# A change to a kernel

A Trainium2 kernel in raw Bass. Each change is traced through the code before it is run; then its result is given, and at the end why.

## The kernel

This version passes the check below. Parts that the changes do not touch are left out, as marked.

~~~python
from contextlib import ExitStack
import concourse.bass as bass
from concourse import mybir
F32 = mybir.dt.float32
F32R = mybir.dt.float32r
U32 = mybir.dt.uint32
I32 = mybir.dt.int32
BF16 = mybir.dt.bfloat16
ALU = mybir.AluOpType
ACT = mybir.ActivationFunctionType
AX = mybir.AxisListType
P = 128
MASKED = -float(2**100)
EPS = 1e-5
class At:
# ... lines 16 to 20 left out
    def count(self, each, more=0):
        return self.quad * (4 * each) + (self.phase * each + more)
# ... lines 23 to 26 left out
def moe_attention(nc, x, ctx, mask, maskT, Wq, bq, Wk, bk, Wv, bv, Wo, bo, Wr, W1, b12, W2, out):
    S, B, D = x.shape
    KL = ctx.shape[2]
    E, _, HID = W1.shape
    H, DH = 16, 8
    G, J = 4, 4
    R = 32
    MHI, BLO, BHI, MSK, USED = 24, 26, 27, 31, 28
    NCH = B // 2
    HC = HID // P
    TB = 512
    NTOK = B * S
    TN = TB // P
    NT = (2 * NTOK + E * (TB - 1)) // TB
    REGION = NTOK + TB
# ... lines 42 to 48 stand in the diff
    N2 = 2 * S
    K2 = 2 * KL
    KW = 256
    with ExitStack() as st:
        sb = lambda name, shape, dt=F32: st.enter_context(nc.sbuf_tensor(name, shape, dt))
        sem = lambda name: st.enter_context(nc.semaphore(name))
# ... lines 55 to 59 left out
        rows = [sb(f"rows{k}", [P, 2, 2, ROW]) for k in range(4)]
        ctxr = [sb(f"ctxr{k}", [P, KW]) for k in range(4)]
        xch, xcl = (sb(f"xcT{k}", [P, 2, N2 + KW], F32R) for k in "hl")
        xcTh, xcTl = ([x[:, k] for k in range(2)] for x in (xch, xcl))
        part = [sb(f"part{k}", [P, 2 * N2], F32R) for k in range(2)]
        qs = [sb(f"qs{k}", [P, 2, G, S], F32R) for k in range(2)]
        ks = [sb(f"ks{k}", [P, G, K2], F32R) for k in range(3)]
        qb = [sb(f"qb{k}", [P, 2, G, J, S], F32R) for k in range(2)]
        kb = [sb(f"kb{k}", [P, G, J, K2], F32R) for k in range(2)]
# ... lines 69 to 77 left out
        on = sb("on", [P, H, DH])
# ... lines 79 to 119 left out
        before = sb("before", [P, E], BF16)
        tri = sb("tri", [P, P], BF16)
        trif = sb("trif", [P, P])
        ones = sb("ones", [P, P], BF16)
        eidx = sb("eidx", [P, E])
        region = sb("region", [P, E])
# ... lines 126 to 130 left out
        zrows = sb("zrows", [P, TN, ROW])
        warm = sb("warm", [1, 1])
        thr = sb("thr", [1, E, NTOK // TB])
        over = sb("over", [1, E, NTOK // TB])
        fill = sb("fill", [1, E])
        cum = sb("cum", [1, E])
        gap = sb("gap", [1, E])
        tix = sb("tix", [1, NT, E])
        past = sb("past", [1, NT, E])
        jump = sb("jump", [1, NT, E + 1])
        tile_e = sb("tile_e", [1, NT])
        tile_r = sb("tile_r", [1, NT])
        tab_e = sb("tab_e", [1, NT], I32)
        tab_r = sb("tab_r", [1, NT], I32)
# ... lines 145 to 155 stand in the diff
        hid = sb("hid", [P, 2, HID])
        btile = [sb(f"btile{k}", [P, HC + 1]) for k in range(4)]
        idt = [sb(f"idt{k}", [P, TN], I32) for k in range(4)]
        sht = [sb(f"sht{k}", [P, TN]) for k in range(4)]
        flat = lambda t, spec: t[:].rearrange(f"{spec} -> p ({spec[2:]})")
        zeros = flat(pt_all[NP - 1], "p j q")
        kflat = [flat(kb[k], "p g j n") for k in range(2)]
        qflat = flat(qb[1], "p b g j q")
        wtile = [w.rearrange("p (k w n) -> p k w n", k=2, w=2) for w in
                 (kflat[0][:, 0:4 * HID], kflat[1][:, 0:4 * HID], qflat[:, 0:4 * HID], qflat[:, 4 * HID:8 * HID])]
        xTh, xTl = ([kflat[k][:, 4 * HID + i * TB:4 * HID + (i + 1) * TB] for k in range(2)] for i in range(2))
# ... lines 167 to 173 stand in the diff
        ybuf = flat(qb[1], "p b g j q").bitcast(F32).rearrange("p (k r d) -> p k r d", k=NY, r=2 * TN)
        yin = [ybuf[:, k] for k in range(NY)]
        bank = [st.enter_context(nc.psum_tensor(f"bank{k}", [P, 512], F32)) for k in range(8)]
        wide = bank[0:3]
        scores = bank[3:5]
        heads = bank[5]
        small = bank[6:8]
# ... lines 181 to 183 left out
        kb0_zero, kb1_zero, qb0_zero, qb1_zero = (
            sem(k) for k in ("kb0_zero", "kb1_zero", "qb0_zero", "qb1_zero"))
# ... lines 186 to 199 left out
        mx_done, nm_full, nm_split = sem("mx_done"), sem("nm_full"), sem("nm_split")
# ... lines 201 to 203 left out
        x2t_full, x2t_taken, rl_full, rl_taken = sem("x2t_full"), sem("x2t_taken"), sem("rl_full"), sem("rl_taken")
# ... lines 205 to 207 left out
        pos_full, pos_taken, before_done, placed_done, posf_done, pos_done, kept = (
            sem(k) for k in ("pos_full", "pos_taken", "before_done", "placed_done", "posf_done", "pos_done", "kept"))
# ... lines 210 to 212 left out
        cnt_full, tables, tail_done, early_full, early_read, early, led = (
            sem(k) for k in ("cnt_full", "tables", "tail_done", "early_full", "early_read", "early", "led"))
        x_tile, w_tile, b_tile, y_out = four("x_tile"), four("w_tile"), four("b_tile"), four("y_out")
        xt_full, xt_hi, xt_lo, id_done = (sem(k) for k in ("xt_full", "xt_hi", "xt_lo", "id_done"))
        h_full, h_hi, h_val, h_lo = sem("h_full"), sem("h_hi"), sem("h_val"), sem("h_lo")
        yt_full, yt_taken, yr_full, yr_taken = sem("yt_full"), sem("yt_taken"), sem("yr_full"), sem("yr_taken")
        y_in, fin_a, fin_b = [sem(f"y_in{k}") for k in range(4)], sem("fin_a"), sem("fin_b")
        xd = nc.dram_tensor("xd", (SPARE + TB, ROW), F32, kind="Internal").ap()
        yd = nc.dram_tensor("yd", (2 * NTOK, D), F32, kind="Internal").ap()
        wd = nc.dram_tensor("wd", (E, P, 4 * HID), F32R, kind="Internal").ap()
        maskd = nc.dram_tensor("maskd", (B, KL), F32R, kind="Internal").ap()
# ... lines 224 to 227 left out
        def x_rows(f):
            return xfirst[f.count(1)] if f.count(1) < HEAD else xrow[f.phase]
# ... lines 230 to 243 left out
        UNITS = (("TO0", -1), ("B0", 1), ("B1", 1), ("B2", 1), ("TX", 2), ("B3", 1), ("B4", 1), ("PO0", -1), ("TO1", -1), ("B5", 1), ("B6", 1), ("B7", 1), ("PO1", -1), ("XR", -2), ("RT", -3), ("M", 1), ("K0", 3), ("TH0", 0), ("LG", -2), ("K1", 3), ("Q0", 2), ("V", 2), ("Q1", 2), ("TH1", 0))
# ... lines 245 to 248 left out
        def drained(name, c):
            return {"XR": bank[6], "LG": bank[6], "RT": bank[7]}.get(name) if turn_of(name, c) >= NCH * len(UNITS) else None
        def bank_of(name, c):
            return drained(name, c) or pool[turn_of(name, c) % len(pool)]
        def emptied(name, c):
            kind = name.rstrip("0123456789")
            i = int(name[len(kind):] or 0)
# ... lines 256 to 262 stand in the diff
            while turn > -8 * len(UNITS):
                u, o = UNITS[turn % len(UNITS)]
                if live(turn // len(UNITS) + o) and bank_of(u, turn // len(UNITS) + o) is bank_of(name, c):
                    return emptied(u, turn // len(UNITS) + o)
                turn -= step
# ... lines 268 to 285 left out
        def _(sp):
# ... lines 287 to 294 left out
            for k, b in enumerate((bq, bk)):
                sp.dma_start(bqk[:, k, :], b.rearrange("(a n) -> a n", a=1).to_broadcast([P, D])).then_inc(bias_in, 16)
# ... lines 297 to 307 left out
            sp.dma_start(bob[:, :], bo.rearrange("(a n) -> a n", a=1).to_broadcast([P, D])).then_inc(w_in2, 16)
# ... lines 309 to 318 left out
            def copy_q(c, j):
                if not live(c):
                    return
                if j == 0:
# ... lines 323 to 325 left out
                    else:
                        sp.wait_ge((qb0_zero, qb1_zero)[c], 1)
                sp.dma_start(qb[c % 2][R * j:R * j + USED].rearrange("p b g j q -> p (b g) j q")[:, :, j, :].bitcast(F32),
                             qs[c % 2][R * j:R * j + USED].rearrange("p b g q -> p (b g) q").bitcast(F32)).then_inc(qblk[c % 2], 16)
            def copy_k(c, j):
                if not live(c):
                    return
                if j == 0:
# ... lines 334 to 338 left out
                    else:
                        sp.wait_ge(kb1_zero, 1)
                sp.dma_start(kb[c % 2][R * j:R * j + USED, :, j, :].bitcast(F32),
                             ks[c % 3][R * j:R * j + USED].bitcast(F32)).then_inc(kblk[c % 2], 16)
            def copy_mask(c):
# ... lines 344 to 347 left out
                else:
# ... lines 349 to 351 left out
                    else:
                        sp.wait_ge(kb1_zero, 1)
                sp.dma_start(kb[c % 2][MSK:MSK + 1].rearrange("a g j n -> a (g j) n").bitcast(F32),
                             maskd.bitcast(F32)[2 * c:2 * c + 2, :].rearrange("(a g b) k -> a g (b k)", a=1, g=1).to_broadcast([1, G * J, K2])).then_inc(mask_row[c % 2], 16)
            def copy_maxima(c):
                if not live(c):
                    return
                sp.wait_ge(nm_split, 2 * c + 2)
# ... lines 360 to 362 left out
            def save_weights(m):
                u = split_unit(m - 1)
                if u is not None:
                    sp.wait_ge(w_lower, u + 1)
                    sp.dma_start(wd[u // 4].rearrange("p (k w n) -> p k w n", k=2, w=2)[:, :, u // 2 % 2, u % 2 * HH:(u % 2 + 1) * HH].bitcast(F32),
                                 wsp[:, :, u % 2, :].bitcast(F32)).then_inc(wsave[u % 2], 16)
# ... lines 369 to 374 left out
            def slot(n):
                if n == 0:
                    sp.wait_ge(zrow_done, 2)
                    sp.dma_start(xd[SPARE:SPARE + TB, :].rearrange("(p n) w -> p n w", p=P), zrows[:, :, :]).then_inc(spare_done, 16)
# ... lines 379 to 396 left out
            def expert(t):
                return sp.value_load(tab_e[0:1, bass.ds(t.count(1), 1)], min_val=0, max_val=E - 1)
            def load_weights_of(f, e):
                sp.dma_start(wtile[f.phase].rearrange("p k w n -> p (k w n)").bitcast(F32),
                             wd.bitcast(F32)[bass.ds(e, 1)].rearrange("a p f -> (a p) f")).then_inc(w_tile[f.phase], 16)
            def load_biases(f, e):
                sp.dma_start(btile[f.phase][:, :], bsb[:, bass.ds(e, 1), :].rearrange("p a c -> p (a c)")).then_inc(b_tile[f.phase], 16)
            def load_rows(f):
                row = sp.value_load(tab_r[0:1, bass.ds(f.count(1), 1)], min_val=0, max_val=SPARE)
                sp.dma_start(x_rows(f), xd[bass.ds(row, TB), :].rearrange("(p n) w -> p n w", p=P)).then_inc(x_tile[f.phase], 16)
            def load_expert(f):
                e = expert(f)
                load_weights_of(f, e)
                load_biases(f, e)
# ... lines 411 to 423 stand in the diff
                    for k in range(4):
                        sp.wait_ge(scat[k], 64 * (CUT + 1) // 4)
# ... lines 426 to 444 stand in the diff
                    row = sp.value_load(tab_r[0:1, bass.ds(f.count(1), 1)], min_val=0, max_val=SPARE)
                    sp.wait_ge(xt_full, f.count(1, -3))
                    sp.wait_ge(id_done, f.count(1, -3))
                    sp.dma_start(x_rows(f), xd[bass.ds(row, TB), :].rearrange("(p n) w -> p n w", p=P)).then_inc(x_tile[f.phase], 16)
                    sp.wait_ge(yt_full, f.count(1, -3))
                    load_weights_of(f, e)
                    sp.wait_ge(yt_taken, f.count(1, -3))
                    load_biases(f, e)
# ... lines 453 to 456 left out
            def load_y(k, q):
                sp.dma_start(yin[k], yd.rearrange("(t r) d -> t r d", t=P)[:, bass.ds(q * 2 * TN, 2 * TN), :]).then_inc(y_in[k], 16)
# ... lines 459 to 465 left out
        def _(pool):
# ... lines 467 to 469 left out
            g.affine_select(out=ident[:, :], in_=ident[:, :], compare_op=ALU.not_equal, fill=1.0, base=0,
                            pattern=[[-1, P]], channel_multiplier=1).then_inc(ident_done, 1)
# ... lines 472 to 481 left out
            def fill():
                g.memset(trif[:, :], 1.0).then_inc(kept, 1)
                pool.wait_ge(kept, 1)
                g.affine_select(out=trif[:, :], in_=trif[:, :], compare_op=ALU.is_gt, fill=0.0, base=0,
                                pattern=[[1, P]], channel_multiplier=-1).then_inc(kept, 1)
                g.memset(zrows[:, :, :], 0.0).then_inc(zrow_done, 1)
                pool.wait_ge(zrow_done, 1)
                g.memset(zrows[:, :, D:D + 1].bitcast(I32), NOWHERE).then_inc(zrow_done, 1)
                for k in range(4):
                    g.memset(rows[k][:, :, :, D:ROW], 0.0).then_inc(kept, 1)
                g.iota(eidx[:, :], [[1, E]], base=0, channel_multiplier=0, allow_small_or_imprecise_dtypes=True).then_inc(kept, 1)
                g.iota(region[:, :], [[REGION, E]], base=0, channel_multiplier=0, allow_small_or_imprecise_dtypes=True).then_inc(kept, 1)
# ... lines 494 to 500 stand in the diff
                pool.wait_ge(lnx_done, c + 1)
                for b in range(2):
                    xb = xres[:, 2 * c + b:2 * c + b + 1, :]
                    last = g.tensor_tensor(xb, xb, bob[:, :].rearrange("p (a d) -> p a d", a=1), ALU.add)
                last.then_inc(xbo_done, 1)
# ... lines 506 to 511 left out
                if live(c) and n >= 0:
                    bias_chunk(c)
            def scatter(c, k):
                if not live(c):
                    return
                if k == 0:
# ... lines 518 to 525 stand in the diff
            def root(m):
                if -3 < m <= NCH:
                    pool.wait_ge(ln_chain, 7 * m + 24)
                    g.tensor_tensor(ys[0][:, :], ve[:, :], minus_half[:, :], ALU.pow).then_inc(root_done, 1)
            def upper_ctx(c):
# ... lines 531 to 537 left out
                g.tensor_scalar(xcTh[c % 2][:, N2:N2 + KW], ctxr[c % 4][:, :], 1.0, 0.0, ALU.mult, ALU.add).then_inc(hi_done, 1)
            def lower_ctx(c):
# ... lines 540 to 542 left out
                g.tensor_tensor(xcTl[c % 2][:, N2:N2 + KW], ctxr[c % 4][:, :], xcTh[c % 2][:, N2:N2 + KW], ALU.subtract).then_inc(hl_done, 1)
            def mask_pair(c):
# ... lines 545 to 550 left out
                g.tensor_scalar(mpair[c % 2][:, :], mcol[:, 2 * c:2 * c + 2], 1.0, 0.0, ALU.mult, ALU.add).then_inc(mcol_set, 1)
            def upper_weights(m):
                u = split_unit(m)
                if u is not None:
# ... lines 555 to 557 left out
                    g.tensor_scalar(wsp[:, 0, u % 2, :], hid[:, u % 2, 0:HH], 1.0, 0.0, ALU.mult, ALU.add).then_inc(w_upper, 1)
            def lower_weights(m):
                u = split_unit(m)
                if u is not None:
                    pool.wait_ge(w_upper, u + 1)
                    g.tensor_tensor(wsp[:, 1, u % 2, :], hid[:, u % 2, 0:HH], wsp[:, 0, u % 2, :], ALU.subtract).then_inc(w_lower, 1)
            def second_rows(c):
# ... lines 565 to 567 left out
                if c == 0:
                    pool.wait_ge(kept, 13)
# ... lines 570 to 572 left out
                g.tensor_scalar(rw[:, :, 1, 0:D], rw[:, :, 0, 0:D], 1.0, 0.0, ALU.mult, ALU.add).then_inc(rows2, 1)
                g.tensor_scalar(rw[:, :, :, D:D + 1].bitcast(I32).rearrange("p b k a -> p (b k a)"), idf[:, :], 1.0, 0.0, ALU.mult, ALU.add).then_inc(rows2, 1)
            def next_ids(c):
# ... lines 576 to 578 left out
                g.tensor_scalar(idf[:, :], idf[:, :], 1.0, 4.0, ALU.mult, ALU.add).then_inc(rows2, 1)
# ... lines 580 to 612 left out
            def keep_places(t, n, d):
                f = t + d
                pool.wait_ge(x_tile[f.phase], f.turns(16))
# ... lines 616 to 634 left out
        def _(dve):
            v = nc.vector
            chain = [0]
            def link(ins):
                chain[0] += 1
                ins.then_inc(dve_chain, 1)
                dve.wait_ge(dve_chain, chain[0])
            def put(ins):
                chain[0] += 1
                ins.then_inc(dve_chain, 1)
# ... lines 645 to 707 left out
                v.tensor_scalar(negm[c % 2][0:J * G * 2, :], bank_of("M", c)[0:J * G * 2, 0:S], -1.0, None, ALU.mult).then_inc(nm_split, 1)
# ... lines 709 to 712 left out
                v.scalar_tensor_tensor(negm[c % 2][J * G * 2:2 * J * G * 2, :], bank_of("M", c)[0:J * G * 2, 0:S], -1.0, negm[c % 2][0:J * G * 2, :],
                                       ALU.mult, ALU.subtract).then_inc(nm_split, 1)
# ... lines 715 to 740 left out
            def variance(m):
# ... lines 742 to 744 left out
                v.tensor_scalar(ve[:, :], mv[:, :, 1], EPS, None, ALU.add).then_inc(ln_chain, 1)
            def newton_square(m):
# ... lines 747 to 749 left out
                v.tensor_tensor(yy[:, :], ys[0][:, :], ys[0][:, :], ALU.mult).then_inc(ln_chain, 1)
            def newton_times(m):
# ... lines 752 to 754 left out
                v.scalar_tensor_tensor(vyy[:, :], yy[:, :], -0.5, ve[:, :], ALU.mult, ALU.mult).then_inc(ln_chain, 1)
            def newton_root(m):
# ... lines 757 to 763 left out
                v.scalar_tensor_tensor(ys[1][:, :], vyy[:, :], 1.5, ys[0][:, :], ALU.add, ALU.mult).then_inc(ln_chain, 1)
            def newton_shift(m):
# ... lines 766 to 768 left out
                v.scalar_tensor_tensor(shift[:, :], mv[:, :, 0], -1.0, ys[1][:, :], ALU.mult, ALU.mult).then_inc(ln_chain, 1)
# ... lines 770 to 777 left out
            def router_index(c):
# ... lines 779 to 784 left out
                last.then_inc(rl_taken, 1)
            def router_less(c):
# ... lines 787 to 791 left out
                v.tensor_tensor(topd[:], top[:], top[:, :, 0:1].to_broadcast([P, 2, E]), ALU.subtract).then_inc(top_sub, 1)
            def picks(c):
                if not live(c):
                    return
                dve.wait_ge(rl_taken, c + 1)
                v.tensor_copy(pick[:, :].rearrange("p (b k) -> p b k", b=2), tidx[:, :, 0:2]).then_inc(picked, 1)
            def router_sum(c):
# ... lines 799 to 801 left out
                v.tensor_reduce(tsum[:, :], tope[:], op=ALU.add, axis=AX.X).then_inc(summed, 1)
# ... lines 803 to 807 left out
            def one_hot(c):
# ... lines 809 to 813 left out
                for b in range(2):
                    last = v.tensor_tensor(hot[:, b], pick[:, 2 * b:2 * b + 2].rearrange("p (k a) -> p k a", a=1).to_broadcast([P, 2, E]),
                                           eidx[:].rearrange("p (a e) -> p a e", a=1).to_broadcast([P, 2, E]), ALU.is_equal)
                last.then_inc(hot_done, 1)
            def router_weights(c):
# ... lines 819 to 823 left out
                v.tensor_tensor(rows[c % 4][:, :, :, D + 1], tope[:, :, 0:2],
                                tinv[:].rearrange("p (b a) -> p b a", a=1).to_broadcast([P, 2, 2]),
                                ALU.mult).then_inc(routed, 1)
            def take_count(c):
# ... lines 828 to 832 left out
                v.tensor_tensor(taken[:], hot[:, :, 0, :], hot[:, :, 1, :], ALU.add).then_inc(counted, 1)
            def take_sum(c):
                if not live(c):
                    return
                dve.wait_ge(counted, c + 1)
                if c:
                    dve.wait_ge(before_done, c)
                v.tensor_tensor(taken2[:, :], taken[:, 0, :], taken[:, 1, :], ALU.add).then_inc(summed2, 1)
# ... lines 841 to 855 stand in the diff
                if not live(c):
                    return
                dve.wait_ge(pos_full, c + 1)
                v.tensor_tensor(place[:], bank_of("RT", c)[:, 0:2 * E].rearrange("p (b e) -> p b e", b=2),
                                region[:].rearrange("p (a e) -> p a e", a=1).to_broadcast([P, 2, E]), ALU.add).then_inc(pos_taken, 1)
                dve.wait_ge(summed2, c + 1)
                v.tensor_tensor(before[:, :], before[:, :], taken2[:, :], ALU.add).then_inc(before_done, 1)
                if c == CUT:
                    early_places()
            def places_of(c):
                if not live(c):
                    return
                dve.wait_ge(pos_taken, c + 1)
                for b in range(2):
                    last = v.tensor_tensor(placed[:, 2 * b:2 * b + 2, :], hot[:, b, :, :],
                                           place[:, b:b + 1, :].to_broadcast([P, 2, E]), ALU.mult)
                last.then_inc(placed_done, 1)
            def position(c):
                if not live(c):
                    return
                dve.wait_ge(placed_done, c + 1)
                v.tensor_reduce(posf[:, :], placed[:], op=ALU.add, axis=AX.X).then_inc(posf_done, 1)
            def position_int(c):
                if not live(c):
                    return
                dve.wait_ge(posf_done, c + 1)
                if c >= 4:
                    dve.wait_ge(scat[c % 4], 64 * (c // 4))
                v.tensor_copy(posi[c % 4][:, :], posf[:, :]).then_inc(pos_done, 1)
            v.memset(wst[1][:], 0.0).then_inc(wst_zero, 1)
            put(v.memset(mv[:], 1.0))
# ... lines 887 to 909 left out
            v.tensor_scalar(ve[:, :], mv[:, :, 1], EPS, None, ALU.add).then_inc(ln_chain, 1)
            dve.wait_ge(root_done, 1)
            v.tensor_tensor(yy[:, :], ys[0][:, :], ys[0][:, :], ALU.mult).then_inc(ln_chain, 1)
            dve.wait_ge(ln_chain, 4)
            v.scalar_tensor_tensor(vyy[:, :], yy[:, :], -0.5, ve[:, :], ALU.mult, ALU.mult).then_inc(ln_chain, 1)
            dve.wait_ge(ln_chain, 5)
            v.scalar_tensor_tensor(ys[1][:, :], vyy[:, :], 1.5, ys[0][:, :], ALU.add, ALU.mult).then_inc(ln_chain, 1)
            dve.wait_ge(ln_chain, 6)
            v.scalar_tensor_tensor(shift[:, :], mv[:, :, 0], -1.0, ys[1][:, :], ALU.mult, ALU.mult).then_inc(ln_chain, 1)
            dve.wait_ge(wst_hi, 1)
            v.tensor_tensor(wk3[1][:], wst[0][:], wk3[0][:], ALU.subtract).then_inc(prep, 1)
# ... lines 921 to 928 left out
            v.tensor_scalar(maskf[:, :], maskg[:, :], MASKED, None, ALU.mult).then_inc(mask_f, 1)
            settle()
            put(v.tensor_tensor(zqk[:, :], zq[:, :], bqk[:, 1, :], ALU.mult))
            v.tensor_scalar(mcol[:, :], mcol[:, :], MASKED * SCALE, None, ALU.mult).then_inc(mcol_done, 1)
            settle()
            v.tensor_reduce(zk[:, :], zqk[:].rearrange("p (h d) -> p h d", h=H), op=ALU.add, axis=AX.X).then_inc(z_done, 1)
            dve.wait_ge(wst_hi, 2)
            v.tensor_tensor(wq3[1][:], wst[1][:], wq3[0][:], ALU.subtract).then_inc(prep, 1)
            def second_weights():
                dve.wait_ge(kept, 13)
# ... lines 939 to 941 left out
            def output_bias():
                dve.wait_ge(w_in2, 32)
                dve.wait_ge(bo_done, 1)
                v.tensor_tensor(bob[:, :], heads[:, 64:192], bob[:, :], ALU.add).then_inc(bo_done, 1)
                settle()
            def lower_x(t):
                dve.wait_ge(xt_hi, t.count(1, 1))
                v.tensor_tensor(xTl[t.parity], bank[4][:, :], xTh[t.parity], ALU.subtract).then_inc(xt_lo, 1)
            def slot(n):
# ... lines 951 to 974 left out
                places(n - 3)
                statistics(n)
                places_of(n - 3)
                denominators(n, 0)
                position(n - 3)
                position_int(n - 3)
# ... lines 981 to 1002 left out
            router_inverse(NCH - 2)
            router_weights(NCH - 2)
            take_sum(NCH - 2)
            lower_x(At(0, 0))
            places(NCH - 2)
# ... lines 1008 to 1015 stand in the diff
            picks(NCH - 1)
            one_hot(NCH - 1)
            take_count(NCH - 1)
            take_sum(NCH - 1)
# ... lines 1020 to 1040 stand in the diff
                link(v.tensor_tensor(jump[:, :, 0:E], past[:], gap[:].rearrange("a (j e) -> a j e", j=1).to_broadcast([1, NT, E]), ALU.mult))
                link(v.tensor_reduce(tile_r[:, :], jump[:], op=ALU.add, axis=AX.X))
                v.tensor_scalar(tab_r[:, HEAD:NT], tile_r[:, HEAD:NT], lead_row[:, 0:1], float(SPARE), ALU.add, ALU.min).then_inc(tables, 1)
            def lower(t, c):
                dve.wait_ge(h_val, t.count(HC, c + 1))
                v.tensor_tensor(hhl[:, 1, c, :], hid[:, c % 2, :], hhl[:, 0, c, :], ALU.subtract).then_inc(h_lo, 1)
            def step(t, n):
# ... lines 1048 to 1060 stand in the diff
                        dve.wait_ge(yr_full, p.count(1, 1))
                        if after(n, -1, 2):
                            dve.wait_ge(y_out[(p + -2).phase], (p + -2).turns(64))
                        dve.wait_ge(id_done, p.count(1, 1))
                        v.tensor_tensor(yrow[p.parity][:], bank[6][:, :].rearrange("p (n d) -> p n d", n=TN),
                                        sht[p.phase][:].rearrange("p (n a) -> p n a", a=1).to_broadcast([P, TN, D]), ALU.mult).then_inc(yr_taken, 1)
                if has(n, 0):
                    dve.wait_ge(yt_full, t.count(1, 1))
                    if has(n, -1):
                        dve.wait_ge(yr_full, t.count(1))
                    dve.wait_ge(b_tile[t.phase], t.turns(16))
                    v.tensor_scalar(yT[:, :], ysum[t.parity][:, :], btile[t.phase][:, HC:HC + 1], None, ALU.add).then_inc(yt_taken, 1)
            tiles(step)
            def combine(k, it):
                q = it * NY + k
                dve.wait_ge(y_in[k], it * 16 + 16)
                for i, done in enumerate((fin_a, fin_b)):
                    if i:
                        dve.wait_ge(fin_a, q + 1)
                    xb = xres[:, bass.ds(q * TN, TN), :]
                    v.tensor_tensor(xb, yin[k].rearrange("p (b i) d -> p b i d", i=2)[:, :, i, :], xb, ALU.add).then_inc(done, 1)
# ... lines 1082 to 1085 left out
        def _(act):
            a = nc.scalar
            def clear(blocks, spec):
                dst = flat(blocks, spec).rearrange("p (a n) -> p a n", a=8)
                return dst, zeros[:, 0:dst.shape[2]].rearrange("p (a n) -> p a n", a=1).to_broadcast(list(dst.shape))
            act.dma_start(wst[0], Wk).then_inc(wk_in, 16)
            act.dma_start(wraw[:, 0, :], Wq).then_inc(wq_in, 16)
            act.wait_ge(consts, 2)
            dst, src = clear(kb[0], "p g j n")
# ... lines 1095 to 1100 stand in the diff
            for c in range(3):
                a.activation(wst[1][:].rearrange("p g j r -> p (g j) r")[:, :, 8 * c:8 * c + 8], zsrc, ACT.Copy).then_inc(wst_done, 1)
            a.activation(wst[1][:].rearrange("p g j r -> p (g j) r")[:, :, BLO:BHI + 1],
                         zk[:].rearrange("p (h d) -> p h d", d=1).to_broadcast([P, H, 2]), ACT.Copy).then_inc(wst_done, 1)
            act.wait_ge(wst_done, 4)
            a.activation(wq3[0][:], wst[1][:], ACT.Copy).then_inc(wst_hi, 1)
            def halve_q(c, i):
# ... lines 1108 to 1113 left out
                a.activation(part_of(f"Q{i}")[:, 0:2 * N2].rearrange("p (g n) -> p g n", g=2), bank_of(f"Q{i}", c)[:, 0:2 * N2].rearrange("p (g n) -> p g n", g=2),
                             ACT.Identity, bias=lift[0][:, 0:1], scale=rowsel[0][:, 0:1]).then_inc(qp_done, 1)
            def halve_k(c, i):
# ... lines 1117 to 1122 left out
                a.activation(part_of(f"K{i}")[:, 0:2 * KW].rearrange("p (g n) -> p g n", g=2)[:, :, 0:K2],
                             bank_of(f"K{i}", c)[:, 0:2 * KW].rearrange("p (g n) -> p g n", g=2)[:, :, 0:K2],
# ... lines 1125 to 1136 left out
            def take_heads(c, b):
# ... lines 1138 to 1142 left out
                a.activation(ots[b][:].rearrange("p g q -> p (g q)"), heads[:, :], ACT.Copy).then_inc(ot_taken, 1)
            def take_on(c, b):
# ... lines 1145 to 1149 left out
                a.activation(onT[:, :], bank_of(f"TO{b}", c)[:, 0:S], ACT.Copy).then_inc(ont_taken, 1)
            def take_values(c):
# ... lines 1152 to 1158 left out
                a.activation(vs[c % 2][:, :, :, 0:DH].rearrange("p b h d -> p (b h) d"),
                             bank_of("V", c)[0:KL, 0:2 * D].rearrange("p (b h d) -> p (b h) d", b=2, h=H), ACT.Copy).then_inc(v_taken, 1)
            def upper_norm(c):
# ... lines 1162 to 1168 left out
                a.activation(xcTh[c % 2][:, 0:N2], bank_of("TX", c)[:, 0:N2], ACT.Identity, bias=one[:, 0:1]).then_inc(hx_done, 1)
# ... lines 1170 to 1191 left out
            def take_rows(c):
# ... lines 1193 to 1197 left out
                a.activation(x2s[:, :], bank_of("XR", c)[:, 0:N2], ACT.Copy).then_inc(x2t_taken, 1)
# ... lines 1199 to 1205 left out
            def upper_x(t, n, d):
                f = t + d
                act.wait_ge(xt_full, f.count(1, 1))
                if after(n, d, 2):
                    act.wait_ge(h_full, f.count(HC, -HC))
                a.activation(xTh[f.parity], bank[4][:, :], ACT.Copy).then_inc(xt_hi, 1)
            first_norm(0)
            def slot(n):
                norm_x(n + 2)
# ... lines 1215 to 1220 stand in the diff
                exponential(n, 4)
                exponential(n, 5)
                take_on(n - 1, 1)
                norm_rows(n - 2)
                take_heads(n, 0)
                take_rows(n - 2)
                exponential(n, 6)
                exponential(n, 7)
                halve_k(n + 3, 0)
                take_heads(n, 1)
                halve_k(n + 3, 1)
                halve_q(n + 2, 0)
# ... lines 1233 to 1243 stand in the diff
            take_rows(NCH - 1)
            router_exp(NCH - 1)
            a.activation(warm[:, :], ident[0:1, 0:1], ACT.Gelu)
            def step(t, n):
                f = t + 1
                for c in range(HC):
                    if has(n, 1):
# ... lines 1251 to 1253 left out
                        act.wait_ge(h_full, f.count(HC, c + 1))
                        a.activation(hhl[:, 0, c, :], bank[c][:, :], ACT.Gelu, bias=bias).then_inc(h_hi, 1)
                        if c >= 2 or n != -1:
                            act.wait_ge(h_lo, f.count(HC, c - 1))
# ... lines 1258 to 1261 left out
            for q in range(NQ):
                act.wait_ge(fin_b, q + 1)
                act.dma_start(out[:, bass.ds(q * TN, TN), :],
                              xres[:, bass.ds(q * TN, TN), :]).then_inc(out_done, 16)
            act.wait_ge(out_done, 16 * NQ)
        @block.tensor
        def _(pe):
            t_ = nc.tensor
# ... lines 1270 to 1272 left out
            t_.matmul(heads[:, 0:D], mean_of[:, :], wraw[:, 0, :], start=True, stop=True).then_inc(z_full, 1)
            def output_bias():
                pe.wait_ge(w_in, 3 * 16)
                pe.wait_ge(w_in2, 32)
                t_.matmul(heads[:, 64:192], bvT[:, :], wraw[:, 3, :], start=True, stop=True).then_inc(bo_done, 1)
# ... lines 1278 to 1328 left out
            def turn_on(c, b):
# ... lines 1330 to 1333 left out
                t_.transpose(bank_of(f"TO{b}", c)[:, 0:S], on[:].rearrange("p h d -> p (h d)"), ident[:, :]).then_inc(ont_full, 1)
            def project_out(c, b):
# ... lines 1336 to 1339 left out
                t_.matmul(bank_of(f"PO{b}", c)[:, 0:D], onT[:, :], wraw[:, 3, :], start=True, stop=True).then_inc(wo_full, 1)
# ... lines 1341 to 1402 left out
            def rank(c):
# ... lines 1404 to 1406 left out
                if c:
                    pe.wait_ge(before_done, c)
# ... lines 1409 to 1416 left out
                if c == CUT:
                    pe.wait_ge(before_done, CUT + 1)
                    t_.matmul(bank_of("RT", c)[:, 2 * E:3 * E], ones[:, :], before[:, :], start=True, stop=True).then_inc(early_full, 1)
            def turn_maxima(c):
# ... lines 1421 to 1424 left out
                t_.transpose(bank_of("M", c)[0:J * G * 2, 0:S], mx[c % 2][:].rearrange("p b g j -> p (b g j)"), ident[:, :]).then_inc(nm_full, 1)
            def turn_x(t, n, d):
                f = t + d
                pe.wait_ge(x_tile[f.phase], f.turns(16))
                if not (n == -1 and d == 1):
                    pe.wait_ge(xt_lo, f.count(1))
# ... lines 1431 to 1433 left out
            def slot(n):
# ... lines 1435 to 1469 left out
                project_k(n + 3, 1)
                project_q(n + 2, 0)
                values(n + 2)
                project_q(n + 2, 1)
                turn_heads(n, 1)
# ... lines 1475 to 1483 stand in the diff
                t_.matmul(small[0][:, 0:E], ones[:, :], before[:, :], start=True, stop=True).then_inc(cnt_full, 1)
            pe.wait_ge(exp_done, 8 * NCH)
            turn_x(At(-1, 3), -1, 1)
            rank(NCH - 2)
            turn_rows(NCH - 1)
# ... lines 1489 to 1492 left out
            pe.wait_ge(rl_taken, NCH - 2)
            pe.wait_ge(pos_taken, NCH - 3)
            def step(t, n):
                for c in range(HC):
                    cs = slice(c * P, (c + 1) * P)
                    if has(n, 0):
                        w, y = wtile[t.phase], ysum[t.parity]
                        if c == 0:
                            if after(n, 0, 2):
                                pe.wait_ge(yt_taken, t.count(1, -1))
                        pe.wait_ge(h_hi, t.count(HC, c + 1))
                        t_.matmul(y[:, :], w[:, 0, 1, cs], hhl[:, 0, c, :], start=c == 0, stop=False)
                        t_.matmul(y[:, :], w[:, 1, 1, cs], hhl[:, 0, c, :], start=False, stop=False)
                        pe.wait_ge(h_lo, t.count(HC, c + 1))
                        last = t_.matmul(y[:, :], w[:, 0, 1, cs], hhl[:, 1, c, :], start=False, stop=c == HC - 1)
                        if c == HC - 1:
                            last.then_inc(yt_full, 1)
                    if has(n, 1):
                        f = t + 1
                        w, xh, xl = wtile[f.phase], xTh[f.parity], xTl[f.parity]
                        if c == 0:
                            pe.wait_ge(xt_lo, f.count(1, 1))
                            pe.wait_ge(w_tile[f.phase], f.turns(16))
                        if n != -1:
                            pe.wait_ge(h_val, t.count(HC, c + 1))
                        t_.matmul(bank[c][:, :], w[:, 0, 0, cs], xh, start=True, stop=False)
                        t_.matmul(bank[c][:, :], w[:, 0, 0, cs], xl, start=False, stop=False)
                        t_.matmul(bank[c][:, :], w[:, 1, 0, cs], xh, start=False, stop=True).then_inc(h_full, 1)
# ... lines 1521 to 1531 stand in the diff
                        pe.wait_ge(yt_taken, p.count(1, 1))
                        if n == 1:
                            pe.wait_ge(tables, 2)
                        else:
                            pe.wait_ge(yr_taken, p.count(1))
                        for j in range(TN):
                            last = t_.transpose(bank[6][:, j * P:(j + 1) * P], yT[:, j * P:(j + 1) * P], ident[:, :])
                        last.then_inc(yr_full, 1)
            tiles(step)
def laid_out(inputs):
    import numpy as np
    a = {name: np.asarray(value) for name, value in inputs.items()}
    E, HID, D = a['L0_ffn_W2'].shape
# ... lines 1545 to 1559 left out
def kernel(**inputs):
# ... lines 1561 to 1570 left out
    B, S, D = inputs["x"].shape
# ... lines 1572 to 1575 left out
~~~

## The check

Each version is built for the chip and then run in the instruction-level simulator with its race detector on. The run must end, and the outputs must be finite and agree with the reference within bounds. A version can fail by a data race, a semaphore race, a deadlock, NaN or inf, wrong values, a read of memory that it has not written, or a refusal by the build. The simulator fills memory that was never written with NaN and refuses most reads of bytes that still belong to an earlier tile. The race detector takes semaphore waits and drains, with what follows from them, as order. Queue order serves between TensorE's matmuls and transposes, except in the row-tile case below; on another engine it does not order a compute instruction's write after an earlier compute instruction's read, whatever the distance. It also counts as data races, when nothing orders them, two engines on one PSUM bank and 32-partition quadrant, reads included; two matmuls from different row tiles of one tiling mode into one bank and quadrant; and two Pool instructions in which different Q7 cores both read or both write the same 16 partitions, the cores being counted from each operand's start partition. A wait on an engine's compute instruction covers its earlier compute instructions. Most reads of SBUF or PSUM bytes last written under another tensor's name are refused, padding included.

## Change 1, to the kernel above

~~~diff
--- before.py
+++ after.py
@@ -42,7 +42,8 @@
     SPARE = E * REGION
     ROW = D + 4
     NOWHERE = 1 << 20
-    HEAD = 3
+    LEADS = 3
+    HEAD = 5
     CUT = NCH - 5
     NQ = B // TN
     SCALE = float(DH) ** -0.5
@@ -145,11 +146,13 @@
         tab_t = sb("tab_t", [1, E], I32)
         most = sb("most", [1, E])
         most_i = sb("most_i", [1, E], U32)
-        lead = sb("lead", [1, 1])
+        keyed = sb("keyed", [1, E])
+        lead = sb("lead", [1, 2])
         lead_at = sb("lead_at", [1, E + 1])
+        second_at = sb("second_at", [1, E])
         lead_step = sb("lead_step", [1, E])
         lead_row = sb("lead_row", [1, 1])
-        lead_ofs = sb("lead_ofs", [1, HEAD])
+        lead_ofs = sb("lead_ofs", [1, LEADS])
         rest = sb("rest", [1, E])
         bsb = sb("bsb", [P, E, HC + 1])
         wsp = sb("wsp", [P, 2, 2, HID // 2], F32R)
@@ -167,7 +170,7 @@
         hhl = flat(qb[0], "p b g j q").rearrange("p (k c t) -> p k c t", k=2, c=HC)
         xrow = [rows[k][:].rearrange("p a b w -> p (a b) w") for k in range(4)]
         xfirst = [w[:, 0:TN * ROW].bitcast(F32).rearrange("p (n w) -> p n w", n=TN) for w in
-                  (flat(xch, "p c n"), flat(xcl, "p c n"), flat(ks[2], "p g n"))]
+                  (flat(xch, "p c n"), flat(xcl, "p c n"), flat(ks[2], "p g n"), flat(wsp, "p a b h"), flat(ks[0], "p g n"))]
         yT = flat(ots[0], "p g q")
         yrow = [vs_all[0][:, k].rearrange("p h r -> p (h r)").rearrange("p (n d) -> p n d", n=TN) for k in range(2)]
         NY = 4
@@ -256,7 +259,7 @@
             return {"Q": (uq_done, 2 * c + i + 1), "K": (uk_done, 2 * c + i + 1), "B": (mx_done, 8 * c + i + 1),
                     "S": (exp_done, 8 * c + i + 1), "V": (v_taken, c + 1), "XR": (x2t_taken, c + 1), "TX": (tx_taken, c + 1),
                     "TH": (on_done, 2 * c + i + 1), "TO": (ont_taken, 2 * c + i + 1), "PO": (x1_done, 2 * c + i + 1),
-                    "M": (nm_split, 2 * c + 2), "LG": (rl_taken, c + 1), "RT": (early_read, 1) if c == CUT else (early, 1) if c == NCH - 2 else (pos_taken, c + 1)}[kind]
+                    "M": (nm_split, 2 * c + 2), "LG": (rl_taken, c + 1), "RT": (early_read, 1) if c == CUT else (pos_taken, c + 1)}[kind]
         def bank_free(name, c):
             step = 1 if drained(name, c) else len(pool)
             turn = turn_of(name, c) - step
@@ -411,13 +414,12 @@
             def clear_tails():
                 sp.wait_ge(early, 1)
                 for e in range(E):
-                    row = sp.value_load(tab_t[0:1, e:e + 1], min_val=0, max_val=SPARE - TB - 2 * P)
-                    sp.dma_start(xd[bass.ds(row, TB + 2 * P), :].rearrange("(p a n) w -> p a (n w)", p=P, a=3),
-                                 zrows[:, 0:2, :].rearrange("p (a n) w -> p a (n w)", a=1).to_broadcast([P, 3, 2 * ROW])).then_inc(tail_done, 16)
+                    row = sp.value_load(tab_t[0:1, e:e + 1], min_val=0, max_val=SPARE - TB)
+                    sp.dma_start(xd[bass.ds(row, TB), :].rearrange("(p n) w -> p n w", p=P), zrows[:, :, :]).then_inc(tail_done, 16)
             def step(t, n):
                 if n == -1:
                     start = [t + d for d in range(1, 5)]
-                    sp.wait_ge(led, 1)
+                    sp.wait_ge(led, 2)
                     sp.wait_ge(bq_full, 8 * NCH)
                     load_expert(start[0])
                     load_expert(start[1])
@@ -426,19 +428,28 @@
                     sp.wait_ge(q_full, 2 * NCH)
                     sp.wait_ge(k_full, 2 * NCH)
                     sp.wait_ge(b_full, 8 * NCH - 16)
-                    for f in start[:HEAD]:
+                    for f in start:
                         load_rows(f)
+                    load_rows(t + HEAD)
                     sp.wait_ge(b_full, 8 * NCH)
                     load_expert(start[2])
+                    load_expert(start[3])
+                    return
+                if n == 0:
+                    f = t + 4
+                    e = expert(f)
+                    sp.wait_ge(yt_full, f.count(1, -3))
+                    load_weights_of(f, e)
+                    sp.wait_ge(yt_taken, f.count(1, -3))
+                    load_biases(f, e)
                     clear_tails()
+                    return
+                if n == HEAD - 4:
                     sp.wait_ge(tables, 2)
-                    load_expert(start[3])
                     sp.wait_ge(tail_done, 16 * E)
                     sp.wait_ge(spare_done, 16)
                     for k in range(4):
                         sp.wait_ge(scat[k], 64 * (NCH // 4))
-                    load_rows(start[3])
-                    return
                 if has(n, 4):
                     f = t + 4
                     e = expert(f)
@@ -494,7 +505,7 @@
                 g.iota(idf[:, :], [[2, 2], [1, 2]], base=0, channel_multiplier=2 * B, allow_small_or_imprecise_dtypes=True).then_inc(kept, 1)
                 g.iota(thr[:], [[0, E], [TB, NTOK // TB]], base=0, channel_multiplier=0, allow_small_or_imprecise_dtypes=True).then_inc(kept, 1)
                 g.iota(tix[:], [[1, NT], [0, E]], base=-HEAD, channel_multiplier=0, allow_small_or_imprecise_dtypes=True).then_inc(kept, 1)
-                g.iota(lead_ofs[:], [[TB, HEAD]], base=0, channel_multiplier=0, allow_small_or_imprecise_dtypes=True).then_inc(kept, 1)
+                g.iota(lead_ofs[:], [[TB, LEADS]], base=0, channel_multiplier=0, allow_small_or_imprecise_dtypes=True).then_inc(kept, 1)
                 g.iota(jump[:, :, E], [[TB, NT]], base=-HEAD * TB, channel_multiplier=0, allow_small_or_imprecise_dtypes=True).then_inc(kept, 1)
                 pool.wait_ge(kept, 13)
             def bias_chunk(c):
@@ -518,8 +529,6 @@
                     pool.wait_ge(pos_done, c + 1)
                     pool.wait_ge(routed, c + 1)
                     pool.wait_ge(rows2, 3 * c + 2)
-                    if c == NCH - 1:
-                        pool.wait_ge(tail_done, 16 * E)
                 g.indirect_dma_start(xd, bass.IndirectOffsetOnAxis(ap=posi[c % 4][:, k:k + 1], axis=0),
                                      rows[c % 4][:, k // 2, k % 2, :], None,
                                      bounds_check=SPARE - 1, oob_is_err=False).then_inc(scat[c % 4], 16)
@@ -841,15 +850,20 @@
             def early_places():
                 dve.wait_ge(early_full, 1)
                 counts = bank_of("RT", CUT)[0:1, 2 * E:3 * E]
-                link(v.max(most[:, :], counts))
-                v.max_index(most_i[:, :], most[:, :], counts).then_inc(early_read, 1)
+                v.scalar_tensor_tensor(keyed[:, :], counts, float(E), eidx[0:1, :], ALU.mult, ALU.add).then_inc(early_read, 1)
                 dve.wait_ge(early_read, 1)
-                link(v.tensor_copy(lead[:, :], most_i[:, 0:1]))
-                put(v.tensor_copy(tab_e[:, 0:HEAD], lead[:, 0:1].to_broadcast([1, HEAD])))
-                v.scalar_tensor_tensor(tab_r[:, 0:HEAD], lead[:, 0:1].to_broadcast([1, HEAD]), float(REGION), lead_ofs[:, :],
-                                       ALU.mult, ALU.add).then_inc(led, 1)
-                link(v.tensor_scalar(lead_at[:, 0:E], eidx[0:1, :], lead[:, 0:1], None, ALU.is_equal))
-                put(v.tensor_scalar(lead_row[:, :], lead_at[:, 0:1], float(HEAD * TB), None, ALU.mult))
+                link(v.max(most[:, :], keyed[:, :]))
+                link(v.max_index(most_i[:, :], most[:, :], keyed[:, :]))
+                link(v.tensor_copy(lead[:, :], most_i[:, 0:2]))
+                for k, tiles_of in enumerate((slice(0, LEADS), slice(LEADS, HEAD))):
+                    size = tiles_of.stop - tiles_of.start
+                    put(v.tensor_copy(tab_e[:, tiles_of], lead[:, k:k + 1].to_broadcast([1, size])))
+                    v.scalar_tensor_tensor(tab_r[:, tiles_of], lead[:, k:k + 1].to_broadcast([1, size]), float(REGION), lead_ofs[:, 0:size],
+                                           ALU.mult, ALU.add).then_inc(led, 1)
+                link(v.tensor_scalar(lead_at[:, 0:E], eidx[0:1, :], lead[:, 0:1], float(LEADS), ALU.is_equal, ALU.mult))
+                link(v.tensor_scalar(second_at[:, :], eidx[0:1, :], lead[:, 1:2], float(HEAD - LEADS), ALU.is_equal, ALU.mult))
+                link(v.tensor_tensor(lead_at[:, 0:E], lead_at[:, 0:E], second_at[:, :], ALU.add))
+                put(v.tensor_scalar(lead_row[:, :], lead_at[:, 0:1], float(TB), None, ALU.mult))
                 put(v.tensor_tensor(lead_step[:, :], lead_at[:, 1:E + 1], lead_at[:, 0:E], ALU.subtract))
                 settle()
             def places(c):
@@ -1008,8 +1022,6 @@
             places_of(NCH - 2)
             position(NCH - 2)
             position_int(NCH - 2)
-            dve.wait_ge(early_full, 2)
-            v.tensor_tensor(tab_t[:, :], bank_of("RT", NCH - 2)[0:1, 2 * E:3 * E], region[0:1, :], ALU.add).then_inc(early, 1)
             router_max(NCH - 1)
             router_less(NCH - 1)
             router_index(NCH - 1)
@@ -1020,21 +1032,18 @@
             router_sum(NCH - 1)
             router_inverse(NCH - 1)
             router_weights(NCH - 1)
-            places(NCH - 1)
-            places_of(NCH - 1)
-            position(NCH - 1)
-            position_int(NCH - 1)
             def make_fills():
                 dve.wait_ge(cnt_full, 1)
+                v.tensor_tensor(tab_t[:, :], small[0][0:1, 0:E], region[0:1, :], ALU.add).then_inc(early, 1)
                 link(v.tensor_tensor(over[:], small[0][0:1, 0:E].rearrange("a (e j) -> a e j", j=1).to_broadcast([1, E, NTOK // TB]), thr[:], ALU.is_gt))
                 link(v.tensor_reduce(fill[:, :], over[:], op=ALU.add, axis=AX.X))
-                link(v.scalar_tensor_tensor(rest[:, :], lead_at[:, 0:E], -float(HEAD), fill[:, :], ALU.mult, ALU.add))
+                link(v.tensor_tensor(rest[:, :], fill[:, :], lead_at[:, 0:E], ALU.subtract))
                 link(v.tensor_tensor_scan(cum[:, :], rest[:, :], rest[:, :], 0.0, ALU.add, ALU.max))
             def make_experts():
                 link(v.tensor_tensor(past[:], tix[:], cum[:].rearrange("a (j e) -> a j e", j=1).to_broadcast([1, NT, E]), ALU.is_ge))
                 put(v.tensor_scalar(gap[:, :], rest[:, :], -float(TB), float(REGION), ALU.mult, ALU.add))
                 link(v.tensor_reduce(tile_e[:, :], past[:], op=ALU.add, axis=AX.X))
-                put(v.scalar_tensor_tensor(gap[:, :], lead_step[:, :], float(HEAD * TB), gap[:, :], ALU.mult, ALU.add))
+                put(v.scalar_tensor_tensor(gap[:, :], lead_step[:, :], float(TB), gap[:, :], ALU.mult, ALU.add))
                 v.tensor_scalar(tab_e[:, HEAD:NT], tile_e[:, HEAD:NT], float(E - 1), None, ALU.min).then_inc(tables, 1)
             def make_rows():
                 settle()
@@ -1048,13 +1057,18 @@
                 for c in range(HC):
                     if has(n, 1):
                         lower(t + 1, c)
-                    if n == -1 and c == 0:
-                        make_fills()
-                    if n == -1 and c == 1:
-                        make_experts()
                     if c == 1 and has(n, 2):
                         lower_x(t + 2)
-                    if n == -1 and c == 2:
+                    if n == -1 and c == 1:
+                        places(NCH - 1)
+                        places_of(NCH - 1)
+                        position(NCH - 1)
+                        position_int(NCH - 1)
+                    if n == 0 and c == 0:
+                        make_fills()
+                    if n == 0 and c == 1:
+                        make_experts()
+                    if n == 0 and c == 2:
                         make_rows()
                     if c == 2 and has(n, -1):
                         p = t + -1
@@ -1095,6 +1109,8 @@
             act.dma_start(dst.bitcast(F32), src).then_inc(kb0_zero, 16)
             act.wait_ge(wk_in, 16)
             a.activation(wk3[0][:], wst[0], ACT.Copy).then_inc(wst_hi, 1)
+            a.activation(*clear(qb[0], "p b g j q"), ACT.Copy).then_inc(qb0_zero, 1)
+            a.activation(*clear(kb[1], "p g j n"), ACT.Copy).then_inc(kb1_zero, 1)
             act.wait_ge(wst_zero, 1)
             act.wait_ge(z_done, 1)
             zsrc = zq[:].rearrange("p (h d) -> p h d", h=H)
@@ -1215,6 +1231,8 @@
                 exponential(n, 0)
                 take_on(n - 1, 0)
                 upper_norm(n + 2)
+                if n == -1:
+                    a.activation(*clear(qb[1], "p b g j q"), ACT.Copy).then_inc(qb1_zero, 1)
                 exponential(n, 1)
                 exponential(n, 2)
                 exponential(n, 3)
@@ -1233,11 +1251,6 @@
                 take_values(n + 2)
                 router_exp(n - 2)
                 halve_q(n + 2, 1)
-                if n == -2:
-                    a.activation(*clear(qb[0], "p b g j q"), ACT.Copy).then_inc(qb0_zero, 1)
-                    a.activation(*clear(kb[1], "p g j n"), ACT.Copy).then_inc(kb1_zero, 1)
-                if n == -1:
-                    a.activation(*clear(qb[1], "p b g j q"), ACT.Copy).then_inc(qb1_zero, 1)
             slots(slot, NCH + 1)
             upper_x(At(-1, 3), -1, 1)
             norm_rows(NCH - 1)
@@ -1475,9 +1488,6 @@
                 if n == -1:
                     output_bias()
             slots(slot, NCH + 1)
-            def count_some():
-                pe.wait_ge(before_done, NCH - 1)
-                t_.matmul(bank_of("RT", NCH - 2)[:, 2 * E:3 * E], ones[:, :], before[:, :], start=True, stop=True).then_inc(early_full, 1)
             def count_all():
                 pe.wait_ge(before_done, NCH)
                 pe.wait_ge(rl_taken, NCH)
@@ -1521,11 +1531,10 @@
                     if c == 1 and has(n, 2):
                         turn_x(t, n, 2)
                     if c == 0 and n == -1:
-                        count_some()
                         logits(NCH - 1)
                     if c == 2 and n == -1:
                         rank(NCH - 1)
-                    if c == HC - 1 and n == -1:
+                    if c == 0 and n == 0:
                         count_all()
                     if c == 2 and has(n, -1):
                         p = t + -1
~~~

### Trace

1. The hunks in order.
 - Constants: `LEADS = 3`, `HEAD = 5`.
 - Buffers: `keyed`, `second_at` are new, `lead` becomes [1,2], `lead_ofs` [1,LEADS].
 - `xfirst` gains views of `wsp` and `ks[0]`.
 - `emptied`: RT of chunk NCH-2 is now freed by `pos_taken`.
 - SP: `clear_tails` writes TB rows per expert; `led` wait 2; start-up loads five row tiles; n == 0 gets its own branch; n == HEAD-4 = 1 holds the table and scatter waits.
 - Pool: `lead_ofs` iota; the last scatter loses its `tail_done` wait.
 - DVE: `early_places` picks two experts; `tab_t` moves into `make_fills`; places(NCH-1) moves into step n == -1, fills to n == 0.
 - ACT: three clears move earlier.
 - PE: `count_some` removed, `count_all` moves to n == 0, c == 0.

2. Is the top-two selection sound? `keyed = counts*E + eidx` makes distinct keys, so `v.max` and `max_index` give two distinct indices. `most` is [1,E] and the eight-wide max fits if E is 8, as the passing `most`/`most_i` imply. Keys are integers far below 2^24. `link` separates each step. `led` rises once per loop trip, to 2, and SP waits 2. DVE reads `eidx` from Pool; `one_hot` of earlier chunks already reads it, so its wait precedes. `counts` is PSUM plus an SBUF second input: legal. `early_read` fires after the only PSUM read, so the RT bank is free then.

3. Does the table arithmetic agree? `lead_at` holds 3 at the first expert, 2 at the second, 0 elsewhere. Its column E feeds `lead_step` through `lead_at[:, 1:E+1]`; that column was read before the change too and is set in an unseen line. `rest = fill - lead_at`; `lead_row = lead_at[0]*TB`; `lead_step*TB` replaces `*HEAD*TB`. For expert e, start row is e*REGION + (lead_at[e] + j)*TB, and the telescoping sum gives that. The in-place `tensor_tensor(lead_at, lead_at, second_at)` follows links. `rest` goes negative if a lead has fewer full tiles than granted; counts at CUT and full counts decide that. The early tiles must also lie wholly within placed rows.

4. Are those lead rows filled at load time? SP waits on `scat[k] >= 64*(CUT+1)/4`, covering chunks 0..CUT. The second expert needs 2*TB = 1024 rows by then, the first 3*512 = 1536. The sizes B and S are not printed; the loading relies on drawn inputs. S = 128 by `P` use (`ident` transposes, `on` [P,...]); NTOK = 128*B. By `iota(idf, ... channel_multiplier=2*B)` likewise. With E = 8, two picks per token, average placed per expert at CUT is (CUT+1)*256*2/8 = 64*(CUT+1). CUT+1 = B/2 - 4. For B = 64, CUT+1 = 28 gives 1792 on average; the first and second largest exceed 1536 and 1024. For B = 32, CUT+1 = 12 gives 768 on average, and the former three-tile lead would already need twice the average. The sizes are unseen; the second demand is the smaller one.

5. Do lead and tail clears collide? `clear_tails` now uses final counts: `tab_t = count + e*REGION`, clearing rows count..count+TB-1. REGION = NTOK + TB, so count+TB fits and the maximum SPARE - TB holds: (E-1)*REGION + NTOK = SPARE - TB exactly. Final counts come after all ranks, so no scatter writes a cleared row; the removed Pool wait on `tail_done` is not needed for overlap in addresses. A race detector with dynamic row addresses compares the addresses executed; these are disjoint. Lead tile reads are below the counts at CUT, and cleared rows lie above the final counts, so those are disjoint too, given step 4.

6. `tab_t` is read by `sp.value_load` after `early >= 1`, whose increment follows the write. `small[0]` is `bank[6]`: `count_all` writes it at n == 0, c == 0 after `rl_taken >= NCH`. Is bank 6 otherwise used? The `turn` transposes go into bank[6] at c == 2 for has(n,-1). At n == 1 PE waits `tables >= 2`, kept in `if n == 1`. Is has(0,-1) true? If p = t-1 is tile -1 it is outside the tiles, so the first output turn is n == 1, with the `make_fills` reads ended by `tables` 2 in n == 0. DVE's reads precede that. The passing code has the same test at n == 1.

7. Does n == 0 deadlock? PE at c == 0, n == 0 has `count_all` after waiting `before_done >= NCH`. DVE reaches `places(NCH-1)` at n == -1, c == 1, which waits `pos_full >= NCH`, from `rank(NCH-1)` at PE n == -1, c == 2. DVE before it: `lower(t+1, 0)` and `lower(t+1, 1)`, waiting `h_val` 1 and 2, from PE's `h_full` at c 0 and 1. Then `lower_x(t+2)` needs `xt_hi`, from ACT and PE `turn_x` at c == 1. PE c == 2 needs only `n != -1` gates, so `rank` is reached. `rank` needs `before_done >= NCH-1`, given by `places(NCH-2)`, and the hot counts of NCH-1, computed before the step. These need `logits(NCH-1)` at PE c == 0, which precedes. ACT needs `h_lo` c-1 at c == 2, meaning lower of chunk 0: done before places. ACT's c == 3 wait is h_lo of chunk 1, also done before places. No cycle.

8. SP at n == 0 waits `yt_full >= f.count(1,-3)`, with f = 4: one output, tile 0. Then it clears tails, waiting `early`, from DVE n == 0, c == 0. PE for tiles 0 and 1 needs w_tile of tiles 0..3, loaded at n == -1. Row tiles 0..4 are also loaded there. `load_rows(t + HEAD)` with t = At(-1,3) is tile 4, into `xfirst[4]` = `ks[0]`, with x_tile phase 0 and a second increment. Tile 0 and tile 4 increment the same `x_tile[0]` with both in flight: tile 0's wait `turns(16)` = 16 can be met by a mixture of tile 4's increments. SP queues loads for start[0] through start[3] and then `load_rows(t+HEAD)` with no wait on x_tile[0] between.

9. Does any printed wait lie between them? After `for f in start: load_rows(f)` the next line is `load_rows(t + HEAD)`. `start = [t + d for d in range(1, 5)]` holds tiles 0..3, and with t at tile -1, t+5 is tile 4. `x_tile[f.phase]` for tile 4 is `x_tile[0]`. `turn_x` of tile 0 on PE waits `x_tile[0] >= 16`, while both DMAs are pending. The Trainium skill's DMA page says two DMAs in flight sharing one semaphore let the wait pass before the first has fully landed. `value_load` of `tab_r` orders nothing about completion. In the passing code tile 4's load is behind `xt_full` and `id_done`, so x_tile[0] was already consumed.

10. Remaining places. `ks[0]` as tile 4's buffer: last readers are the `copy_k` DMAs and PE's K use, covered by SP's `b_full`/`kblk` chain only partly; chunk NCH-1 mod 3 decides the last use and the start-up waits come first. `wsp` as tile 3's buffer: its last readers are the `wsave` DMAs and Pool; the waits are left out. The early clears on ACT read `zeros`, a flat view of `pt_all[NP-1]`, which the kb[0] clear reads earlier after `consts`.

11. Weighing: arithmetic, tails and ordering across engines close. Step 8 does not: two DMAs on `x_tile[0]` are outstanding while a wait for 16 can be met by either. That holds on every schedule, since nothing orders tile 4's increment after tile 0's increment or after PE's wait for tile 0. The forecast is a semaphore race, ahead of any possible data race on the reused buffers.

Verdict before the run: it fails with a semaphore race (chance of passing: 14 in 100).

### Result

The version failed with a semaphore race.

~~~text
SemaphoreRace: PE (I-17623) waits for semaphore $215 x_tile0 >= 16, which can be met by SP (I-955) (incremented it to 16) and also by SP (I-1011) (incremented it to 32): on hardware the wait may pass after either.
~~~

## Trying a fix

Steps 8 and 9 found it: PE's wait for `x_tile0 >= 16` belongs to tile 0, SP's increment to 16 to its load, and the increment to 32 to `load_rows(t + HEAD)`. SP must see 16 before it issues that fifth load.

~~~diff
--- before.py
+++ after.py
@@ -431,4 +431,5 @@
                     for f in start:
                         load_rows(f)
+                    sp.wait_ge(x_tile[start[0].phase], start[0].turns(16))
                     load_rows(t + HEAD)
                     sp.wait_ge(b_full, 8 * NCH)
~~~

SP's new wait orders tile 4's increment after the increment that tile 0's waits count, for PE and Pool alike. Tile 0's load is already issued and needs nothing later, so no deadlock arises. The later `x_tile` loads wait for `xt_full` and `id_done`. Remaining risks are unprinted waits on the old uses of `wsp` and `ks[0]`, the PSUM bank that step n == 0 writes first, and the counts at `CUT`. These weigh less than the closed race. Chance of passing: 74 in 100.

The patched version passed the check.

The patched version passes, so the wait closes the race and no other fault showed in the simulator; it was not run on a chip. The patch cures the fault and keeps all five early row loads. It gives up overlap: SP issues tile 4's load, and `load_expert(start[2])` and `load_expert(start[3])` behind it, only after tile 0's rows have landed. A semaphore of tile 4's own would avoid that wait, with the counts of the later tiles of phase 0 lowered to match; that was not run.

## Why change 1 failed

The deciding rule comes from the message and from the Trainium skill's DMA page: two DMAs in flight on one semaphore can mix their engine increments, so a wait for one full count can pass with data missing. A chip could therefore read stale rows of tile 0 (not run). Before the change, tile 4's load stood behind `xt_full` and `id_done`, after tile 0's rows had been used.

The trace in hindsight. The forecast was right, and steps 8 and 9 decided it.

Step 8 is false in "PE for tiles 0 and 1 needs w_tile of tiles 0..3": tile f waits only for `w_tile[f.phase]`, so tiles 0 and 1 need phases 0 and 1. Step 2 is false in "`link` separates each step": `keyed` is ordered by `dve.wait_ge(early_read, 1)`, and the loop uses `put` and `led`. Step 3 is false in "fewer full tiles than granted": `over` tests the count with `ALU.is_gt` against multiples of `TB` from 0, so `fill` also counts a partly filled last tile, and `rest` goes negative only when `fill` is below the grant.

Step 4 tried values of B that are not printed, and step 10 rested on left-out lines for `wsp` and `ks[0]`. The patched version keeps those buffers and leads, so the simulator met no fault there with the drawn inputs; that settles nothing about a chip.

To carry over. When a prologue is lengthened to issue more DMA loads than there are per-phase semaphores, check that the load that wraps to the first phase is issued after a wait for the earlier load's full count on that semaphore, or after a signal that follows a consumer's wait for that count, as `xt_full` and `id_done` did before the change. A semaphore of its own is another way.
